# A change to a kernel

A Trainium2 kernel in raw Bass for eight cores. Each change is traced through the code before it is run; then its result is given, and at the end why.

## The inputs

The reference program's inputs, by name, type and shape, before any split over the cores:

~~~text
x: float32 [16, 128, 256]
ctx_512: float32 [16, 128, 64]
L0_xattn_Wc: float32 [256, 256]
L0_xattn_bc: float32 [256]
L0_ffn_gate_w: float32 [8, 256]
L0_ffn_w1: float32 [8, 256, 176]
L0_ffn_w3: float32 [8, 256, 176]
L0_ffn_w2: float32 [8, 176, 256]
L0_ffn_sw1: float32 [256, 352]
L0_ffn_sw3: float32 [256, 352]
L0_ffn_sw2: float32 [352, 256]
L1_ffn_router_w: float32 [256, 32]
L1_ffn_router_bias: float32 [32]
L1_ffn_w_gate: float32 [32, 256, 128]
L1_ffn_w_up: float32 [32, 256, 128]
L1_ffn_w_down: float32 [32, 128, 256]
L1_ffn_sw_gate: float32 [256, 256]
L1_ffn_sw_up: float32 [256, 256]
L1_ffn_sw_down: float32 [256, 256]
L2_xattn_Wq: float32 [256, 256]
L2_xattn_Wkv_expand: float32 [512, 64]
L2_xattn_Wout: float32 [256, 256]
L2_ffn_w_gate_up: float32 [2048, 256]
L2_ffn_w_proj: float32 [256, 1024]
L3_ffn_gate_w: float32 [8, 256]
L3_ffn_gate_bias: float32 [8]
L3_ffn_shared_gw: float32 [704, 256]
L3_ffn_shared_dw: float32 [256, 352]
L3_ffn_up_w: float32 [8, 352, 256]
L3_ffn_down_w: float32 [8, 256, 176]
~~~

## The kernel

This version passes the check below. Parts that the changes do not touch are left out, as marked.

~~~python
from collections import namedtuple
from contextlib import ExitStack
import numpy as np
import concourse.bass as bass
from concourse import mybir
from concourse.alu_op_type import AluOpType as ALU
F32 = mybir.dt.float32
F32R = mybir.dt.float32r
BF16 = mybir.dt.bfloat16
ACT = mybir.ActivationFunctionType
AX = mybir.AxisListType.X
CORES = 8
# ... lines 13 to 32 left out
        self.rows = 3 * d
        self.m = ng * (d + 1)
        self.nk = 4 if own_kv else 1
        self.scale = float(np.float32(1.0) / np.sqrt(np.float32(d)))
        self.unit, self.step = UNITS * index, step
ATT = {
    "A0": Attention("A0", 0, 16, 2, False, "x", False, 0, "A0", 0),
    "A1": Attention("A1", 1, 8, 4, False, "x", True, 2, "A1", 8),
    "A2": Attention("A2", 2, 16, 2, True, "q", False, None, "A2", 24),
    "A3": Attention("A3", 3, 8, 4, False, "x", True, 6, "A1", 32),
}
def order(ng):
    res = [("T", 0, 0), ("K", 3, 0), ("F", 0, 0), ("F", 0, 1), ("T", 1, 0), ("K", 1, 0)]
    res += [e for s in range(2, ng) for e in (("F", 0, s), ("K", 1, 0))] + [("F", 1, 0), ("R", 0, 0), ("K", 1, 0), ("F", 1, 1)]
    for n in range(UNITS):
        beside = [("F", 1, s) for s in range(2, ng)] + [("T", 2, 0)] if n == 0 else []
        beside += [("R", n + 1, 0)] if n + 1 < UNITS else []
        beside += [("F", n + 2, s) for s in range(ng)] + [("T", n + 3, 0)] if n + 2 < UNITS else []
        each = -(-len(beside) // ng)
        for s in range(ng):
            res += [("S", n, s)] + [e for e in beside[s * each:(s + 1) * each] if e[1] < UNITS]
            if s:
                res.append(("P", n, s - 1))
            elif n:
                res.append(("P", n - 1, ng - 1))
            if s == 1 and n:
                res.append(("O", n - 1, 0))
    return res + [("P", UNITS - 1, ng - 1), ("O", UNITS - 1, 0)]
def with_others(stages, others, start, every=1):
    res = []
    for i, e in enumerate(stages):
        j, odd = divmod(i - start, every)
        res += [e] + ([others[j]] if odd == 0 and 0 <= j < len(others) else [])
    return res
def with_quant(stages, chunks, start):
    if not chunks:
        return stages
    n = len(chunks) + 3
    at = [start + round(j * (len(stages) - 1 - start) / n) for j in range(n)]
    res = []
    for i, e in enumerate(stages):
        res.append(e)
        for j in range(n):
            if at[j] == i:
                res += [(q, chunks[j - late], 0) for q, late in (("Qo", 3), ("Qk", 2), ("Qs", 1), ("Qw", 1), ("Qa", 0), ("Qg", 0))
                        if 0 <= j - late < len(chunks)]
    return res
N_GU = KD * 2 * 8 * P
TQ_G = 64
TQ_C = 512
N_TQ = (N_GU + 8 * D) // TQ_C
LOW_BY_DVE = range(4, 6)
H_START, H_EVERY, W_START = 12, 3, 32
TQ_F0, TQ_A1, TQ_F1 = 2, 5, 1
BEFORE_A2 = TQ_F0 + TQ_A1 + TQ_F1
ORDER = {"A0": with_others(with_others(order(2), [("H", i, 0) for i in range(4)] + [("L", 0, 0)] + [("H", i, 0) for i in LOW_BY_DVE],
                                       H_START, H_EVERY), [("W", i, 0) for i in LOW_BY_DVE], W_START, 2),
         "A1": with_others(with_quant(order(4), range(TQ_F0, TQ_F0 + TQ_A1), 4), [("M", 0, 0), ("M", 1, 0)], 8),
         "A2": with_quant(order(2), range(BEFORE_A2, N_TQ), 0), "A3": order(4)}
TURNED = {a: [e[:2] for e in ORDER[a] if e[0] in ("T", "R", "O", "Qs")] for a in ORDER}
EI = 176
SHARED = 2 * EI
HIDDEN = SHARED + 8 * EI
NB8 = -(-HIDDEN // P)
HPAD = NB8 * P
NB32 = 34
NBQ = 8
W_UP, W_DOWN, W_C = KD * P, 2 * KD * P, 2 * KD * P + D
class Experts:
    def __init__(self, blocks, step, w, stats, route):
        self.n, self.step, self.w, self.stats, self.route = blocks, step, w, stats, route
F0 = Experts(NB8, 0, 0, 1, 0)
F1 = Experts(NB32, NB8, NB8, 3, 1)
F2 = Experts(NBQ, NB8 + NB32, None, 5, None)
F3 = Experts(NB8, NB8 + NB32 + NBQ, NB8 + NB32, 7, 2)
FFN = {"F0": F0, "F1": F1, "F2": F2, "F3": F3}
NW = 2 * NB8 + NB32
# ... lines 110 to 121 stand in the diff
LW_C = sum(LIN_N[k] * LIN_K[k] for k in LIN_N)
TURNS = ["wc", "F0", "F1", "wq", "wout", "F2", "F3"]
TURN_LN = {"F0": 1, "F1": 3, "wq": 4, "F2": 5, "F3": 7}
PRODUCTS = ["wc", "F0", "F1", "wq", "wout", "F3"]
ROUTER = {"F0": "gate0", "F1": "router1", "F3": "gate3"}
FIRST_TILE_EARLY = ("F1", "F3")
KEYS1_AT = 3
KEYS2_AT = 4
KEYS2_UNITS = range(KEYS2_AT + 4, KEYS2_AT + 4 + 3 * UNITS, 3)
SEMAPHORES = (
    "ld_x0 ld_x1 ld_c ld_b ld_lw st_out0 st_out1 const ident mask pad lwh lwl chain "
    "bn ag ve rs ep "
    "ln_xn ln_t ln_hi ln_lo ln_mm ln_out wcb "
    "re wgt wts wtt wtk sel sw "
    "kx kt k2 vu kv_t kv_hi kv_lo kv_mm kv_out ku_hi ku ku_t k2own "
    "axn qh qhi qlo tq q1 f mx rq q2 st ex pv ot tb rd on o qpad "
    "w0 w1 w2 w3 whi wlo wlo_dve gate gu sil mul wb ah al dn ones sq ss ms rms acc "
    "ld_q0 ld_q1 group q_w q_g q_a q_sum q_s q_k q_d q_r q_out"
).split()
Semaphores = namedtuple("Semaphores", SEMAPHORES)
QUANT_AT = {F0: (range(KEYS1_AT, KEYS1_AT + 2 * TQ_F0, 2), 0),
            F1: (range(KEYS2_UNITS[-1] + 3, KEYS2_UNITS[-1] + 3 + 4 * TQ_F1, 4), TQ_F0 + TQ_A1)}
QUANT_STEPS = (("Qa", 0), ("Qg", 2), ("Qs", 2), ("Qw", 3), ("Qk", 3), ("Qd", 4), ("Qo", 5))
def ge(eng, semaphore, value):
    if value > 0:
        eng.wait_ge(semaphore, value)
def build(nc, x, ctx, lw, bias_c, bias_r, bias_g, wb, qw, out):
    stack = ExitStack()
    with stack:
        def sb(name, shape, dt=F32, where=stack):
            return where.enter_context(nc.sbuf_tensor(name, shape, dt))
        X = sb("X", [P, NT, D])
        CTX = sb("CTX", [P, NT, CD])
        XN = sb("XN", [P, NT, D])
        AO = sb("AO", [P, NT, D])
        XT = sb("XT", [P, 2, KD, T], F32R)
        LW = sb("LW", [P, 2, LW_C], F32R)
        WS = sb("WS", [P, RAW, W_C])
        WH = sb("WH", [P, RING, W_C], F32R)
        WL = sb("WL", [P, RING, W_C], F32R)
        IDENT = sb("IDENT", [P, P])
        GROUP = sb("GROUP", [P, P], BF16)
        IDENTR = sb("IDENTR", [P, P], F32R)
        MQ = sb("MQ", [P, 4 * P], F32R)
        MK = sb("MK", [P, 4 * P], F32R)
        ONES = sb("ONES", [P, 2])
        ONE_SILU = sb("ONE_SILU", [P, 2])
        BC = sb("BC", [P, D])
        BR = sb("BR", [P, 32])
        BG = sb("BG", [P, 8])
        ST6 = sb("ST6", [P, NT, 6])
        MV = sb("MV", [P, NT, 2])
        VE = sb("VE", [P, NT])
        RS = sb("RS", [P, NT])
        HALF = sb("HALF", [P, NT])
        LG = sb("LG", [P, NT, 32])
        WTS = sb("WTS", [P, NT, 2 * HALF_E], F32R)
        WT = sb("WT", [2 * HALF_E, T], F32R)
        SEL8 = sb("SEL8", [2 * HALF_E, HPAD], F32R)
        SEL32 = sb("SEL32", [2 * HALF_E, HALF_E], F32R)
        RT = [sb(f"RT{i}", [P, NT, 32]) for i in range(3)]
        R8 = [sb(f"R8_{i}", [P, NT, 8]) for i in range(6)]
        R1 = sb("R1", [P, NT])
        RI = sb("RI", [P, NT])
        RD = sb("RD", [P, 2, 16])
        ON = sb("ON", [P, 2, P])
        QX = sb("QX", [P, UNITS, BANK], F32R)
        KS1 = {"A1": sb("KS1_A1", [P, UNITS, 4 * P], F32R)}
        VU = {"A1": sb("VU_A1", [P, UNITS, 4, 36])}
        WQ = sb("WQ", [P, N_GU + NBQ * D], F32R)
        KU = sb("KU", [P, 2, BANK], F32R)
        KK = sb("KK", [P, NT, D])
        KX = KU[:, 0]
        XTC = KU[0:CD, 1].rearrange("p (h t) -> p h t", h=2)
        with ExitStack() as first_keys:
            KS1["A0"] = sb("KS1_A0", [P, UNITS, 2 * P], F32R, first_keys)
            VU["A0"] = sb("VU_A0", [P, UNITS, 2, 34], F32, first_keys)
# ... lines 199 to 215 left out
        S = Semaphores(*(stack.enter_context(nc.semaphore(n)) for n in SEMAPHORES))
# ... lines 217 to 229 left out
        def routed_at(f, i):
            return max(0, i - 2) + {F0: 0, F1: NB8 - 2, F2: 0, F3: NB8 + NB32 - 4}[f]
        def routed(f):
            return f in (F0, F1, F3)
        def down_bank(f, t):
            return B[5][:, bass.ts(t, D)] if f is F1 else B[6 + t][:, 0:D]
# ... lines 236 to 259 left out
        def _(sp):
# ... lines 261 to 276 left out
            for idx in range(RAW, NW):
# ... lines 278 to 282 left out
                for c in range(2, N_TQ):
                    before = c - 2
                    if before < TQ_F0:
                        after = QUANT_AT[F0][0][before] + 3 + AHEAD + RAW
                    elif before < TQ_F0 + TQ_A1:
                        after = F0.n - 1 + AHEAD + RAW
                    elif before < BEFORE_A2:
                        after = F1.w + QUANT_AT[F1][0][before - TQ_F0 - TQ_A1] + 3 + AHEAD + RAW
                    else:
                        after = F1.w + F1.n - 1 + AHEAD + RAW
# ... lines 293 to 300 left out
        def _(pool):
# ... lines 302 to 362 left out
            def split_low(idx):
                pool.wait_ge(S.whi, idx + 1)
                nc.gpsimd.tensor_tensor(WL[:, idx % RING], WS[:, idx % RAW], WH[:, idx % RING].bitcast(F32),
# ... lines 366 to 396 left out
            def early(f):
                for i in range(EARLY):
                    split_low(f.w + AHEAD + i)
            def experts(f):
                for i in range(f.n):
                    ahead = f.w + i + AHEAD
                    if FIRST_SPLIT <= ahead < NW and not (f is not F0 and i < EARLY):
                        split_low(ahead)
                    if f is F1:
# ... lines 406 to 461 left out
        def _(act):
            def split_high(idx):
                act.wait_ge(WSEM[idx % RAW], 16 * (idx // RAW + 1))
                if idx >= RING:
                    act.wait_ge(S.dn, step_of(idx - RING) + 1)
                nc.scalar.copy(WH[:, idx % RING], WS[:, idx % RAW]).then_inc(S.whi, 1)
# ... lines 468 to 514 left out
                    if stage == "T":
                        act.wait_ge(S.tq, u0 + 1)
                        if n >= 2:
                            act.wait_ge(S.f, q0 - a.ng)
                        nc.scalar.copy(QXT1[:, n % 2], B[4 + TURNED[a.name].index(("T", n)) % 2][:]).then_inc(S.q1, 1)
                        if n + 1 < UNITS:
                            query_high(a, xbase, n + 1)
                    if stage == "R":
                        act.wait_ge(S.rq, u0 + 1)
                        if n >= 2:
                            act.wait_ge(S.st, q0 - a.ng)
                        nc.scalar.copy(QXT2[:, n % 2], B[4 + TURNED[a.name].index(("R", n)) % 2][:]).then_inc(S.q2, 1)
                    if stage == "S":
                        act.wait_ge(S.st, q0 + s + 1)
                        ge(act, S.pv, q0 + s - 3)
                        nc.scalar.activation(EX[:, (q0 + s) % 4], B[2 + s % 2][:], ACT.Exp, scale=a.scale).then_inc(S.ex, 1)
                    if stage == "P" and s == a.ng - 1:
                        act.wait_ge(S.pv, q0 + a.ng)
                        if n >= 2:
                            act.wait_ge(S.tb, u0 - 1)
                        nc.scalar.copy(OT[0:a.m, n % 2], B[6 + n % 2][0:a.m]).then_inc(S.ot, 1)
                    quant(stage, n)
                    if stage == "H":
                        split_high(n)
                    if stage == "L":
                        act.wait_ge(S.ld_lw, 16)
                        nc.scalar.copy(LW[:, 0], LWRAW[:]).then_inc(S.lwh, 1)
                    if stage == "M":
                        act.wait_ge(S.mask, 2)
                        nc.scalar.copy((MQ, MK)[n][:], (KK, AO)[n][:].rearrange("p t d -> p (t d)")).then_inc(S.mask, 1)
            def exponentials(f):
                if f is F0:
                    act.wait_ge(S.re, 1)
                    nc.scalar.activation(R8[1][:], R8[0][:], ACT.Exp).then_inc(S.ep, 1)
                else:
                    act.wait_ge(S.ln_out, out_at("F1" if f is F1 else "F3") + 1)
                    n = 32 if f is F1 else 8
                    nc.scalar.activation((RT if f is F1 else R8)[0][:], LG[:, :, 0:n], ACT.Exp).then_inc(S.ep, 1)
            def own_keys(at):
                if at == 0:
                    act.wait_ge(S.kv_t, 1)
                    nc.scalar.copy(XTC[:, 0], B[6][0:CD, 0:T]).then_inc(S.kv_hi, 1)
                if at == 3:
                    a = ATT["A2"]
                    act.wait_ge(S.vu, 3)
                    for t in range(NT):
                        act.wait_ge(S.kv_mm, t + 1)
                        of_v = B[6 + t][:, D:].rearrange("p (u g j d) -> p u g j d", u=2, g=a.ng, j=4)
                        for u in range(2):
                            for g in range(a.ng):
                                c = g * (a.d + 1)
                                nc.scalar.copy(VU["A2"][:, 2 * t + u, 4 * g:4 * g + 4, c:c + a.d], of_v[:, u, g])
                        nc.scalar.copy(KK[:, t], B[6 + t][:, 0:D]).then_inc(S.kv_out, 1)
                if at + KEYS2_AT - 4 in KEYS2_UNITS:
                    n = KEYS2_UNITS.index(at + KEYS2_AT - 4)
                    act.wait_ge(S.ku_t, n + 1)
                    act.wait_ge(S.pad, 3)
                    a = ATT["A2"]
                    for g in range(a.ng):
                        row = slice(g * a.slot, (g + 1) * a.slot)
                        last = nc.scalar.copy(KS2[row, n, :, g], B[6 + n % 2][row].rearrange("p (j k) -> p j k", j=4))
                    last.then_inc(S.k2own, 1)
            def experts(f):
                def silu(i):
                    n = f.step + i
                    act.wait_ge(S.gate, n + 1)
                    ge(act, S.mul, n - 2)
                    nc.scalar.activation(SIL[:, n % 3], B[n % 2][:, 0:T], ACT.Silu).then_inc(S.sil, 1)
                def hidden_high(i):
                    n = f.step + i
                    act.wait_ge(S.mul, n + 1)
                    if f is F2:
                        ge(act, S.ss, i - 1)
                        nc.scalar.activation(SQ[:, i % 2], hidden(n), ACT.Square).then_inc(S.sq, 1)
                    ge(act, S.dn, n - 2)
                    nc.scalar.copy(AH[:, n % 3], hidden(n)).then_inc(S.ah, 1)
                def token_weights():
                    act.wait_ge(S.wtt, f.route + 1)
# ... lines 593 to 611 stand in the diff
            act.wait_ge(S.ident, 1)
            nc.scalar.copy(IDENTR[:], IDENT[:]).then_inc(S.ident, 1)
            attention(ATT["A0"], 0)
            high("wc")
            high("F0")
            exponentials(F0)
            experts(F0)
            early(F1)
            attention(ATT["A1"], UNITS)
            high("F1")
            exponentials(F1)
            experts(F1)
            high("wq")
            early(F3)
            attention(ATT["A2"])
            first_silu()
            high("wout")
            high("F2")
            experts(F2)
            attention(ATT["A3"], 2 * UNITS)
            high("F3")
            exponentials(F3)
            experts(F3)
        @block.vector
        def _(dve):
            linked = [0]
            def link(ins):
                ins.then_inc(S.chain, 1)
                linked[0] += 1
                dve.wait_ge(S.chain, linked[0])
            def stats(k, t):
                n = NT * k + t
                nc.vector.bn_stats(ST6[:, t], X[:, t]).then_inc(S.bn, 1)
                dve.wait_ge(S.bn, n + 1)
                nc.vector.bn_aggr(MV[:, t], ST6[:, t]).then_inc(S.ag, 1)
                dve.wait_ge(S.ag, n + 1)
                nc.vector.tensor_scalar(VE[:, t:t + 1], MV[:, t, 1:2], LN_EPS, None, ALU.add).then_inc(S.ve, 1)
            def normalise(k, t, cols, signal):
                dve.wait_ge(S.rs, NT * k + t + 1)
                nc.vector.tensor_scalar(XN[:, t, cols], X[:, t, cols], MV[:, t, 0:1], RS[:, t:t + 1],
                                        ALU.subtract, ALU.mult).then_inc(signal, 1)
            def keys(name):
                a, j = ATT[name], key_index(name)
                kx = KX.rearrange("p (c s) -> p c s", s=a.slot)
                of_ctx = CTX[:].rearrange("p b (c d) -> p (b c) d", d=a.d)
                dve.wait_ge(S.ld_c, 16)
                ge(dve, S.kt, j)
                nc.vector.memset(kx[:, :, a.rows:].bitcast(F32), -1.0)
                nc.vector.tensor_copy(kx[:, :, a.d:2 * a.d], of_ctx)
                link(nc.vector.tensor_copy(kx[:, :, 0:a.d], of_ctx))
                nc.vector.tensor_tensor(kx[:, :, 2 * a.d:3 * a.d], of_ctx, kx[:, :, 0:a.d].bitcast(F32),
                                        ALU.subtract).then_inc(S.kx, 1)
            def turn(name):
                if name in TURN_LN and name not in FIRST_TILE_EARLY:
                    for t in range(NT):
                        normalise(TURN_LN[name], t, slice(0, D), S.ln_xn)
                for t in range(NT):
                    if name in FIRST_TILE_EARLY and t:
                        normalise(TURN_LN[name], t, slice(0, D), S.ln_xn)
                    dve.wait_ge(S.ln_hi, turn_at(name) + t + 1)
                    hi = XT[:, 0, :, tokens(t)]
                    nc.vector.tensor_tensor(XT[:, 1, :, tokens(t)], turn_bank(name, t)[:, 0:D].rearrange("p (c q) -> p c q", c=KD),
                                            hi.bitcast(F32), ALU.subtract).then_inc(S.ln_lo, 1)
            def product(name, stats_of=None):
                for t in range(NT):
                    dve.wait_ge(S.ln_mm, mm_at(name) + t + 1)
                    got = B[2 + t][:, 0:D]
                    if name == "wq":
                        nc.vector.tensor_copy(AO[:, t], got).then_inc(S.ln_out, 1)
                        continue
                    if name == "wc":
                        dve.wait_ge(S.wcb, t + 1)
                    nc.vector.tensor_tensor(X[:, t], got, X[:, t], ALU.add).then_inc(S.ln_out, 1)
                    dve.wait_ge(S.ln_out, out_at(name) + t + 1)
                    stats(stats_of, t)
            def logits(f):
                name = {F0: "F0", F1: "F1", F3: "F3"}[f]
# ... lines 689 to 692 left out
                nc.vector.tensor_scalar(LG[:, :, 0:n], got, 1.0 if f is F0 else -1.0, None, ALU.mult).then_inc(S.ln_out, 1)
                if f is F0:
# ... lines 695 to 714 left out
            def route_of_8(f, part):
                r0, r1, r5 = R8[0][:], R8[1][:], R8[5][:]
                soft = f is F0
# ... lines 718 to 740 left out
            def weights_in_two(v, at, n):
                high, low = WTS[:, :, at:at + n], WTS[:, :, HALF_E + at:HALF_E + at + n]
                link(nc.vector.tensor_copy(high, v))
                nc.vector.tensor_tensor(low, v, high.bitcast(F32), ALU.subtract).then_inc(S.wgt, 1)
# ... lines 745 to 812 left out
                    dve.wait_ge(S.q_w, c + 1)
                    nc.vector.tensor_tensor(QS[:, k], QK[:, k], QW[:, k], ALU.subtract).then_inc(S.q_d, 1)
                    dve.wait_ge(S.q_d, c + 1)
                    nc.vector.tensor_tensor(QK[:, k], QW[:, k], QS[:, k], ALU.add).then_inc(S.q_r, 1)
            def attention(a, to_stats=None):
                dve.wait_ge(S.qpad, a.index + 1)
                for n in range(2):
                    queries(a, n)
                on = a.index // 2 * UNITS
                for stage, n, s in ORDER[a.name]:
                    u0, q0 = a.unit + n, a.step + n * a.ng
                    if stage == "F":
                        dve.wait_ge(S.f, q0 + s + 1)
                        maxima = slots(QX[:, n], a)[:, :, :, a.rows]
                        jn = 4 // a.ng
                        of_step = B[s % 2][:].rearrange("p (j g k) -> p j g k", j=jn, g=a.ng)
                        maxima = maxima[:, s * jn:(s + 1) * jn]
                        nc.vector.tensor_reduce(maxima, of_step, AX, ALU.max).then_inc(S.mx, 1)
                        if n < 2 and s == a.ng - 1:
                            queries(a, n + 2)
                    if stage == "O":
                        b, cols = n // 2, bass.ts(n % 2, P)
                        if a.to_x and n == 2:
                            dve.wait_ge(S.qhi, a.unit + 2)
                            normalise(to_stats, 0, slice(0, D), S.ln_xn)
                        dve.wait_ge(S.tb, u0 + 1)
                        bank = B[4 + TURNED[a.name].index(("O", n)) % 2]
                        got = bank[:, 0:4 * a.m].rearrange("p (j g c) -> p j g c", j=4, g=a.ng)
                        rd = RD[:, n % 2, 0:4 * a.ng].rearrange("p (j g) -> p j g", j=4)
                        nc.vector.reciprocal(rd, got[:, :, :, a.d]).then_inc(S.rd, 1)
                        dve.wait_ge(S.rd, u0 + 1)
                        dst = ON[:, n % 2] if a.to_x else AO[:, b, cols]
                        done = nc.vector.tensor_tensor(heads(dst, a), got[:, :, :, 0:a.d],
                                                       rd.unsqueeze(3).to_broadcast([P, 4, a.ng, a.d]), ALU.mult)
                        if a.to_x:
                            done.then_inc(S.on, 1)
                            dve.wait_ge(S.on, on + n + 1)
                            done = nc.vector.tensor_tensor(X[:, b, cols], X[:, b, cols], ON[:, n % 2], ALU.add)
                        done.then_inc(S.o, 1)
                        if a.to_x and n % 2:
                            dve.wait_ge(S.o, u0 + 1)
                            stats(to_stats, b)
                    if stage in ("Qs", "Qk"):
                        quant(stage, n, B[4 + TURNED[a.name].index(("Qs", n)) % 2])
                    if stage == "W":
                        dve.wait_ge(S.whi, n + 1)
                        nc.vector.tensor_tensor(WL[:, n % RING], WS[:, n % RAW], WH[:, n % RING].bitcast(F32),
                                                ALU.subtract).then_inc(S.wlo_dve, 1)
            def own_keys():
                dve.wait_ge(S.kv_hi, 1)
                nc.vector.tensor_tensor(XTC[:, 1], B[6][0:CD, 0:T], XTC[:, 0].bitcast(F32), ALU.subtract).then_inc(S.kv_lo, 1)
            def experts(f, to_stats=None):
                def weigh(i):
                    n = f.step + i
                    dve.wait_ge(S.sil, n + 1)
                    dve.wait_ge(S.wb, routed_at(f, i) + 1)
                    nc.vector.tensor_tensor(SIL[:, n % 3], B[4][:, 0:T], SIL[:, n % 3], ALU.mult).then_inc(S.sw, 1)
                def mul(i):
                    n = f.step + i
                    if routed(f) and i >= 2:
                        weigh(i)
                        dve.wait_ge(S.sw, routed_at(f, i) + 1)
                    else:
                        dve.wait_ge(S.sil, n + 1)
                    dve.wait_ge(S.gu, n + 1)
                    ge(dve, S.al, n - 1)
                    nc.vector.tensor_tensor(hidden(n), B[2 + n % 2][:, 0:T], SIL[:, n % 3], ALU.mult).then_inc(S.mul, 1)
                def low(i):
                    n = f.step + i
                    dve.wait_ge(S.ah, n + 1)
                    ge(dve, S.dn, n - 2)
                    nc.vector.tensor_tensor(AL[:, n % 3], hidden(n), AH[:, n % 3].bitcast(F32), ALU.subtract).then_inc(S.al, 1)
                def route(part):
                    if f is F1:
                        route_of_32(f, part)
                    elif f is not F2:
                        route_of_8(f, part)
# ... lines 890 to 912 stand in the diff
                    for t in range(NT):
                        nc.vector.tensor_scalar(R1[:, t:t + 1], B[4 + t][:, 0:1], 1.0 / (f.n * P), RMS_EPS,
                                                ALU.mult, ALU.add).then_inc(S.ms, 1)
                for t in range(NT):
                    at = NT * (F0, F1, F2, F3).index(f) + t
                    if f is F2:
                        dve.wait_ge(S.rms, t + 1)
                        done = nc.vector.scalar_tensor_tensor(out=X[:, t], in0=B[6 + t][:, 0:D], scalar=RI[:, t:t + 1],
                                                              in1=X[:, t], op0=ALU.mult, op1=ALU.add)
                    else:
                        done = nc.vector.tensor_tensor(X[:, t], down_bank(f, t), X[:, t], ALU.add)
                    done.then_inc(S.acc, 1)
                    if to_stats:
                        dve.wait_ge(S.acc, at + 1)
                        stats(to_stats, t)
            nc.vector.memset(XT[:, 0].bitcast(F32), 1.0)
            nc.vector.memset(ONES[:], 1.0).then_inc(S.ones, 1)
            for t in range(NT):
                dve.wait_ge((S.ld_x0, S.ld_x1)[t], 16)
                stats(0, t)
                if t == 0:
                    keys("A0")
            attention(ATT["A0"])
            turn("wc")
            product("wc", 1)
            turn("F0")
            experts(F0, 2)
            attention(ATT["A1"], 3)
            turn("F1")
            experts(F1, 4)
            turn("wq")
            product("wq")
            attention(ATT["A2"])
            turn("wout")
            product("wout", 5)
            turn("F2")
            experts(F2, 6)
            attention(ATT["A3"], 7)
            turn("F3")
            experts(F3)
        @block.tensor
        def _(pe):
            def three(res, l_hi, l_lo, r_hi, r_lo, first=True, last=True, halves=False):
                nc.tensor.matmul(res, l_hi, r_hi, start=first, stop=False, skip_group_check=halves)
                nc.tensor.matmul(res, l_hi, r_lo, start=False, stop=False, skip_group_check=halves)
                return nc.tensor.matmul(res, l_lo, r_hi, start=False, stop=last, skip_group_check=halves)
            def keep_clock(n, bank, by, of):
                for _ in range(n):
                    nc.tensor.matmul(bank[:, 0:of.shape[1]], by, of, start=True, stop=True)
            def keys(name, bank):
                j = key_index(name)
                pe.wait_ge(S.kx, j + 1)
                for n in range(UNITS):
                    last = nc.tensor.transpose(bank[:, tokens(n)], KX[:, tokens(n)].bitcast(F32), IDENT[:])
                last.then_inc(S.kt, 1)
            def turn(name):
                for t in range(NT):
                    if name not in ("wc", "wout") and t == (name in FIRST_TILE_EARLY):
                        keep_clock(IDLE_TURN[name], B[1], IDENTR[:], KS1["A0" if name == "F0" else "A1"][:, 0])
                    if name in TURN_LN:
                        pe.wait_ge(S.ln_xn, xn_at(name) + t + 1)
                        src = XN
                    else:
                        a = ATT["A0" if name == "wc" else "A2"]
                        pe.wait_ge(S.o, a.unit + 2 * t + 2)
                        src = AO
                    for c in range(KD):
                        last = nc.tensor.transpose(turn_bank(name, t)[:, tokens(c)], src[:, t, tokens(c)], IDENT[:])
                    last.then_inc(S.ln_t, 1)
                    if name in FFN and (t == 0 or name == "F2"):
                        keep_clock(2, B[1], IDENTR[:], KS1["A0" if name == "F0" else "A1"][:, 0])
            def router(name):
                n, at = LIN_N[ROUTER[name]], LIN_AT[ROUTER[name]]
                for t in range(NT):
                    res = B[5][:, bass.ts(t, n)]
                    for part in range(2):
                        pe.wait_ge((S.ln_hi, S.ln_lo)[part], turn_at(name) + t + 1)
# ... lines 990 to 1011 left out
            def attention(a):
# ... lines 1013 to 1058 left out
                for stage, n, s in ORDER[a.name]:
# ... lines 1060 to 1063 left out
                    elif stage == "F":
                        for_maxima(n, s)
                    elif stage == "R":
                        pe.wait_ge(S.mx, a.step + (n + 1) * a.ng)
                        queries("R", n, S.rq)
                    elif stage == "S":
# ... lines 1070 to 1073 left out
                    elif stage == "P":
                        values(n, s)
                    elif stage == "Qs":
                        quant(n, turned("Qs", n))
                    elif stage == "K":
                        keep_clock(n, B[3], IDENTR[:], KS1["A1" if a.index else "A0"][:, 0])
                    elif stage == "O":
# ... lines 1081 to 1093 left out
                    for t in range(NT):
                        three(B[6 + t][:], XTC[:, 0, tokens(t)], XTC[:, 1, tokens(t)], LW[0:CD, 0, w],
                              LW[0:CD, 1, w]).then_inc(S.kv_mm, 1)
                if at + KEYS2_AT - 3 in KEYS2_UNITS:
                    n = KEYS2_UNITS.index(at + KEYS2_AT - 3)
                    pe.wait_ge(S.ku, n + 1)
                    pe.wait_ge(S.kv_out, NT)
                    ge(pe, S.k2own, n - 1)
                    for j in range(4):
                        last = nc.tensor.transpose(B[6 + n % 2][:, tokens(j)], KU[:, n % 2, tokens(j)].bitcast(F32), IDENT[:])
                    last.then_inc(S.ku_t, 1)
            def experts(name):
                f = FFN[name]
                def gate_up(i):
                    n = f.step + i
                    if f is F2:
                        pe.wait_ge(S.q_out, N_TQ)
                    else:
                        pe.wait_ge(*low_done(f.w + i))
                        k = (f.w + i) % RING
                    ge(pe, S.sil, n - 1)
                    if i == 0 and f is not F2:
                        router(name)
                    for bank, side, signal in ((B[n % 2], 0, S.gate), (B[2 + n % 2], 1, S.gu)):
                        if side == 1 and routed(f) and i > TURN_AT:
                            weights_to_hidden(i if i > TURN_AT + 1 else TURN_AT)
                        if side == 1:
                            ge(pe, S.al, n - 1)
                        for part in range(2):
                            if i == 0 and side == 0:
                                pe.wait_ge((S.ln_hi, S.ln_lo)[part], turn_at(name) + NT)
                            for c in range(KD):
                                x, first, final = XT[:, part, c], part == 0 and c == 0, part == 1 and c == KD - 1
                                if f is F2:
                                    w = WQ[:, bass.ts((2 * c + side) * NBQ + i, P)]
                                    last = nc.tensor.matmul(bank[:, 0:T], w, x, start=first, stop=final)
                                    continue
                                at = bass.ds(side * W_UP + c * P, P)
                                last = nc.tensor.matmul(bank[:, 0:T], WH[:, k, at], x, start=first, stop=final)
                                if part == 0:
                                    nc.tensor.matmul(bank[:, 0:T], WL[:, k, at], x, start=False, stop=False)
                        last.then_inc(signal, 1)
                def weights_turned():
                    pe.wait_ge(S.wgt, f.route + 1)
                    for t in range(NT):
                        last = nc.tensor.transpose(B[4][0:2 * HALF_E, tokens(t)], WTS[:, t].bitcast(F32), IDENT[:])
                    last.then_inc(S.wtt, 1)
                def weights_to_hidden(i):
                    if i == 2:
                        pe.wait_ge(S.wtk, f.route + 1)
                        pe.wait_ge(S.sel, 4)
                    ge(pe, S.sw, routed_at(f, i))
                    whose = SEL32[:, i - 2:i - 1].to_broadcast([2 * HALF_E, P]) if f is F1 else SEL8[:, bass.ts(i, P)]
                    nc.tensor.matmul(B[4][:, 0:T], whose, WT[:], start=True, stop=True).then_inc(S.wb, 1)
                def down(i):
                    n = f.step + i
                    pe.wait_ge(S.al, n + 1)
                    if f is F1 and i == 0:
                        pe.wait_ge(S.ln_out, out_at("F1") + 1)
                    for t in range(NT):
                        hi, lo = AH[:, n % 3, tokens(t)], AL[:, n % 3, tokens(t)]
                        if f is F2:
                            res, w = B[6 + t][:, 0:D], WQ[:, bass.ds(N_GU + i * D, D)]
                            nc.tensor.matmul(res, hi, w, start=i == 0, stop=False)
                            last = nc.tensor.matmul(res, lo, w, start=False, stop=i == f.n - 1)
                            continue
                        k = (f.w + i) % RING
                        w_hi, w_lo = WH[:, k, W_DOWN:], WL[:, k, W_DOWN:]
                        last = three(down_bank(f, t), hi, lo, w_hi, w_lo, i == 0 and (f is not F1 or t == 0), i == f.n - 1, f is F1)
                    last.then_inc(S.dn, 1)
                def squares(i):
                    pe.wait_ge(S.sq, i + 1)
                    for t in range(NT):
                        last = nc.tensor.matmul(B[4 + t][:, 0:2], SQ[:, i % 2, tokens(t)], ONES[:], start=i == 0, stop=i == f.n - 1)
                    last.then_inc(S.ss, 1)
                if f is F2:
                    keep_clock(2, B[1], IDENTR[:], KS1["A1"][:, 0])
# ... lines 1171 to 1186 stand in the diff
                        if stage == "Qs":
                            if f is F0:
                                pe.wait_ge(S.k2, 2)
                            else:
                                pe.wait_ge(S.k2own, UNITS)
                            ge(pe, S.q_s, c)
                            quant(c, B[5 if f is F0 else 6])
                    if f is F1:
                        own_keys(i - KEYS2_AT)
            pe.wait_ge(S.ones, 1)
            of_ones = XT[:, 0].rearrange("p c t -> p (c t)")
            keep_clock(IDLE_START, B[1], XT[:, 0, 0, 0:P], of_ones)
            pe.wait_ge(S.ident, 2)
            keys("A0", B[0])
            keep_clock(IDLE_KEYS, B[1], XT[:, 0, 0, 0:P], of_ones)
            attention(ATT["A0"])
            turn("wc")
            product("wc")
            turn("F0")
            experts("F0")
            keep_clock(IDLE_ATT, B[1], IDENTR[:], KS1["A1"][:, 0])
            attention(ATT["A1"])
            turn("F1")
            experts("F1")
            turn("wq")
            product("wq")
            pe.wait_ge(S.mask, 4)
            attention(ATT["A2"])
            turn("wout")
            product("wout")
            turn("F2")
            experts("F2")
            keep_clock(IDLE_ATT, B[1], IDENTR[:], KS1["A1"][:, 0])
            attention(ATT["A3"])
            turn("F3")
            experts("F3")
def _tiles(w):
    return w.reshape(-1, P, w.shape[1]).transpose(1, 0, 2)
def _blocks(gate, up, down):
    n = -(-gate.shape[1] // P)
    res = np.zeros((n, P, W_C), np.float32)
    def padded(w):
        full = np.zeros((n * P, D), np.float32)
        full[:w.shape[0]] = w
        return full
    for at, w in ((0, gate), (W_UP, up)):
        sides = padded(w.T).reshape(n, P, KD, P)
        res[:, :, at:at + KD * P] = sides.transpose(0, 3, 2, 1).reshape(n, P, KD * P)
    res[:, :, W_DOWN:] = padded(down).reshape(n, P, D)
    return res
def _wide(w):
    return w.transpose(1, 0, 2).reshape(D, -1)
def layout(i):
    lin = {"gate0": i["L0_ffn_gate_w"].T, "wc": i["L0_xattn_Wc"].T, "router1": i["L1_ffn_router_w"],
           "wq": i["L2_xattn_Wq"].T, "wkv": i["L2_xattn_Wkv_expand"].T, "wout": i["L2_xattn_Wout"].T,
           "gate3": i["L3_ffn_gate_w"].T}
    lw = np.zeros((P, LW_C), np.float32)
    for k, w in lin.items():
        c, n = LIN_AT[k], LIN_N[k] * LIN_K[k]
        if k == "wkv":
            lw[0:CD, c:c + n] = w
        else:
            lw[:, c:c + n] = _tiles(w).reshape(P, n)
    cat = np.concatenate
    w0 = _blocks(cat([i["L0_ffn_sw1"], _wide(i["L0_ffn_w1"])], 1), cat([i["L0_ffn_sw3"], _wide(i["L0_ffn_w3"])], 1),
                 cat([i["L0_ffn_sw2"], i["L0_ffn_w2"].reshape(-1, D)]))
    w1 = _blocks(cat([i["L1_ffn_sw_gate"], _wide(i["L1_ffn_w_gate"])], 1), cat([i["L1_ffn_sw_up"], _wide(i["L1_ffn_w_up"])], 1),
                 cat([i["L1_ffn_sw_down"], i["L1_ffn_w_down"].reshape(-1, D)]))
    e3, s3 = i["L3_ffn_up_w"].transpose(0, 2, 1), i["L3_ffn_shared_gw"].T
    w3 = _blocks(cat([s3[:, SHARED:], _wide(e3[:, :, 0:EI])], 1), cat([s3[:, 0:SHARED], _wide(e3[:, :, EI:])], 1),
                 cat([i["L3_ffn_shared_dw"].T, i["L3_ffn_down_w"].transpose(0, 2, 1).reshape(-1, D)]))
    qw = cat([_tiles(i["L2_ffn_w_gate_up"].T).reshape(P, -1), _tiles(i["L2_ffn_w_proj"].T).reshape(P, -1)], 1)
    return {"lw": lw, "bias_c": i["L0_xattn_bc"], "bias_r": i["L1_ffn_router_bias"], "bias_g": i["L3_ffn_gate_bias"],
            "wb": cat([w0, w1, w3]), "qw": qw}
def kernel(**inputs):
    import concourse.bacc as _bacc
    from concourse.bass_utils import run_bass_kernel_spmd as _run
# ... lines 1264 to 1273 left out
~~~

## The check

Each version is built for the chip and then run in the instruction-level simulator with its race detector on. The run must end, and the outputs must be finite and agree with the reference within bounds. A version can fail by a data race, a semaphore race, a deadlock, NaN or inf, wrong values, a read of memory that it has not written, or a refusal by the build. The simulator fills memory that was never written with NaN and refuses most reads of bytes that still belong to an earlier tile.

## Change 1, to the kernel above

~~~diff
--- before.py
+++ after.py
@@ -110,12 +110,12 @@
 IDLE_START, IDLE_KEYS, IDLE_ATT = 9, 3, 18
 IDLE_TURN = {"F0": 13, "F1": 6, "wq": 13, "F2": 13, "F3": 6}
 RAW, RING = 4, 8
-LAG = 3
+LAG = 2
 AHEAD = RING - LAG - 1
 HALF_E = 32
 TURN_AT = 3
 FIRST_SPLIT = 6
-EARLY = 4
+EARLY = RING - AHEAD
 LIN_N = {"gate0": 8, "wc": 256, "router1": 32, "wq": 256, "wkv": 512, "wout": 256, "gate3": 8}
 LIN_K = {k: 1 if k == "wkv" else KD for k in LIN_N}
 LIN_AT = {k: sum(LIN_N[j] * LIN_K[j] for j in list(LIN_N)[:i]) for i, k in enumerate(LIN_N)}
@@ -593,19 +593,17 @@
                     nc.scalar.copy(WT[:], B[4][0:2 * HALF_E, 0:T]).then_inc(S.wtk, 1)
                 for i in range(f.n):
                     silu(i)
-                    if routed(f) and i == TURN_AT:
+                    if routed(f) and i == 2:
                         token_weights()
-                    if i >= 1:
-                        hidden_high(i - 1)
                     if routed(f) and FIRST_SPLIT <= f.w + i + AHEAD < NW and not (f is not F0 and i < EARLY):
                         split_high(f.w + i + AHEAD)
+                    hidden_high(i)
                     if f is F0 and i == KEYS1_AT:
                         keys("A1", B[5])
                     for stage, c in quant_stages(f, i):
                         quant(stage, c)
                     if f is F1:
                         own_keys(i - KEYS2_AT)
-                hidden_high(f.n - 1)
             def early(f):
                 for i in range(EARLY):
                     split_high(f.w + AHEAD + i)
@@ -890,23 +888,20 @@
                 route(0)
                 for i in range(f.n):
                     mul(i)
+                    low(i)
                     if i == 0:
                         route(1)
                         if f is F1:
                             route(2)
-                    elif not (routed(f) and i == 2):
-                        low(i - 1)
                     if i == 1 and routed(f):
                         for part in range(3, 6) if f is F1 else (2,):
                             route(part)
-                        low(1)
                     if f is F1 and i == KEYS2_AT:
                         own_keys()
                     if f is F0 and i == KEYS1_AT - 1:
                         keys("A1")
                     for stage, c in quant_stages(f, i):
                         quant(stage, c, B[5 if f is F0 else 6])
-                low(f.n - 1)
                 dve.wait_ge(S.dn, f.step + f.n)
                 if f is F2:
                     dve.wait_ge(S.ss, f.n)
@@ -1171,16 +1166,15 @@
                 for i in range(f.n + LAG):
                     if i < f.n:
                         gate_up(i)
+                    if f is F2 and i >= LAG:
+                        squares(i - LAG)
+                    if i >= LAG:
+                        down(i - LAG)
+                    if routed(f) and i == TURN_AT:
+                        weights_turned()
+                        weights_to_hidden(2)
                     if routed(f) and i == TURN_AT + 1:
                         weights_to_hidden(i)
-                    if f is F2 and i >= LAG:
-                        squares(i - LAG)
-                    if i >= LAG and not (routed(f) and i == TURN_AT + 1):
-                        down(i - LAG)
-                    if routed(f) and i == TURN_AT:
-                        down(i + 1 - LAG)
-                        weights_turned()
-                        weights_to_hidden(2)
                     if f is F0 and i == KEYS1_AT:
                         keys("A1", B[5])
                     for stage, c in quant_stages(f, i):
~~~

### Trace

**Step 1, the diff in order.**
- Constants: `LAG` 3→2, so `AHEAD = RING - LAG - 1` goes 4→5, and `EARLY = RING - AHEAD` goes 4→3. These touch the WH/WL ring (8), the WS ring (4), and the quant load positions.
- ACT `experts`: `token_weights()` moves from i == 3 to i == 2. `hidden_high(i)` replaces `hidden_high(i - 1)` and follows `split_high`. The tail call goes. Semaphores wtt, wtk, mul, ah, dn, ss.
- DVE `experts`: `low(i)` directly after `mul(i)`, with the special cases and tail removed. Semaphores ah, al.
- PE `experts`: down(i-2) every trip. At i = 3 it precedes `weights_turned` and `weights_to_hidden(2)`; at i = 4 `weights_to_hidden(4)` follows it. The old extra `down(i + 1 - LAG)` and its skip go.

**Step 2, is every weight block split exactly once?** HIDDEN = 352 + 1408 = 1760, so NB8 = 14. F0.w = 0, F1.w = 14, F3.w = 48, NW = 62. A0's list H splits blocks 0..5.
- F0: i + 5 ≥ 6 from i = 1, giving 6..18 at i = 13. `early(F1)` splits 14 + 5 + {0,1,2} = 19, 20, 21.
- F1 skips i < 3 and starts at 22, ending at 14 + 33 + 5 = 52. `early(F3)` splits 53..55. F3 starts at i = 3 with 56 and ends at i = 8 with 61; `< NW` stops the rest.

There is no gap and no repeat. Pool's `split_low` uses the same conditions.

**Step 3, is a ring slot overwritten while read?** `split_high(idx)` waits `S.dn, step_of(idx - RING) + 1`. At trip i the target i+5 replaces block i-3, whose down is issued in PE trip i-1. That trip does not need ACT's trip i, so the wait is satisfiable. The last early block, 21, replaces 13, F0's last, finished before A1. The low half waits `S.whi`, which comes after the dn wait. Both hazards and progress close.

**Step 4, does moving `token_weights` to ACT trip 2 lock up?** ACT at i = 2: silu(2), then wtt, which PE gives in trip 3. PE before that:
- gate_up(3) waits `S.sil` ≥ n-1, meaning silu(0) and silu(1): done. At side 1, `i > TURN_AT` is false. Then al ≥ n-1, meaning low(1).
- low(1) needs hidden_high(1), in ACT trip 1, which needs mul(1). mul(1) has i < 2 and takes the unweighted branch. Done.
- down(1) wants al for block 1, met. `weights_turned` waits wgt, which the DVE route parts in trips 0 and 1 give.

So wtt fires, ACT copies WT, wtk fires, and `weights_to_hidden(2)` gives the first wb. DVE weigh(2) has sil (silu(2) precedes the copy) and wb; mul(2) has gu(2) from PE trip 2. ACT's hidden_high(2) then completes, and low(2) follows. No cycle.

**Step 5, the next PE trips.**
- Trip 4: gate, then `weights_to_hidden(3)` with sw ≥ 1, i.e. weigh(2), met. al ≥ n-1 means low(2), met. down(2). `weights_to_hidden(4)` waits sw ≥ 2, i.e. weigh(3): silu(3) runs after hidden_high(2), gate 3 is done, and wb 2 was given earlier in this trip.
- Trip 5: `weights_to_hidden(5)` needs weigh(4), which needs wb 3 (end of trip 4) and silu(4). silu(4) sits behind hidden_high(3), which needs mul(3); all are available.
- Trip i: weigh(i-1) and low(i-2) depend only on PE trips up to i-1.
- Tail: i = f.n and f.n+1 run down(f.n-2) and down(f.n-1).

Each down runs once, from trip 2 on, and wb covers 2..f.n-1 once. B[4] is overwritten only after sw.

**Step 6, do buffers of depth 2 and 3 still hold?** AH and AL use n % 3, and both writers wait `S.dn, n - 2`, so down(n-3) is finished. SIL uses n % 3 and waits mul ≥ n-2. hidden(n) is defined in left-out lines; mul waits al ≥ n-1, so low(n-2) is over, as an alternating pair needs, and hidden_high(n-2) precedes that low through ah. Gate_up's up bank has the same al wait. The TensorE page says matmuls complete in program order, so a dn count names its block soundly.

Does low(i) straight after mul(i) rest on same-engine order? The Trainium skill's VectorE page warns that such a read is unsafe without a semaphore. Here low waits `S.ah, n + 1`, and that copy waited mul ≥ n+1: ordered.

**Step 7, F2's squares.** hidden_high(i) waits ss ≥ i-1, so squares(i-2), which PE issues in trip i after gate_up(i). gate_up(i) asks only for low(i-2), whose hidden_high asked for squares(i-4), in trip i-2. squares(i-2) needs sq i-1, from hidden_high(i-2). At i = 2: squares(0), hidden_high(2) then passes. SQ's two slots are protected; no cycle.

**Step 8, keys and quant inside the loops.**
- F0: DVE writes kx at i = 2 after low(2). PE's `keys` in trip 3 stands after `weights_to_hidden(2)`, so low(2) can finish first. ACT's `keys("A1", B[5])` at i = 3 now stands behind hidden_high(3), which needs mul(3), hence PE trip 4's wb. PE trip 4 has no wait on these keys. The first Qs is trip 5, waiting k2 ≥ 2. How `keys` raises k2 is left out, but its predecessors are reachable.
- F1: ACT own_keys(0) at i = 4 stands behind hidden_high(4), whose wb(4) comes in PE trip 4 before PE's own_keys. DVE's own_keys waits kv_hi from that ACT trip. PE's own wait lines for early `at` are left out.
- F1's down(0), now in trip 2, writes B[5] where the router's logits were, but waits `S.ln_out, out_at("F1") + 1`, so the DVE read is over.

**Step 9, the loads.** `after` grows by 1 with AHEAD: the F0 chunk positions are 15 and 17, the A1 chunks 22, the F1 chunk 14 + 20 + 3 + 9 = 46 (UNITS taken as 4; its definition is left out), the A2 chunks 56. Would SP block a needed weight behind an attention chunk? The early splits need only 19..21, and loading 22 needs slot 18 freed, which happens in F0's trip 13. F1 needs 22 at i = 3 and 23 afterwards, when A1 is over. For F3: early up to 55, load 56 uses 52's slot, freed in F1's trip 33. This is consistent. The exact waits at lines 278 to 300 are left out.

**Step 10, weighing.** No data race, count mismatch or cycle stands in the printed lines. The riskiest new access is ACT's WT copy from B[4] at trip 2, together with the hidden_high(i) behind it; it is closed by `weights_turned(); weights_to_hidden(2)` standing in PE trip 3 with only low(1) and silu(1) required before it. Remaining doubt lies in left-out Pool, SP and quant waits. The forecast is that the version passes.

Verdict before the run: it passes the check (chance of passing: 84 in 100).

### Result

The version passed the check.

## Why change 1 passed

A near version failed with a data race:

~~~text
PsumBankConflict: PSUM bank conflict (core 0): DVE READ(B4) and the earlier PE WRITE(B4) both use PSUM bank 4, partitions 0-31, and nothing orders them: the earlier instruction is PE instruction #236 and engine DVE is only synchronized with PE instructions through #229.
Prior Instruction I-3346 :  PE Matmult wait:S[sw]>=2 out=[dt.float32@B4_set:[[512, 128], [1, 256]]] in=[dt.float32r@WT_set:[[256, 64], [1, 256]], dt.float32r@SEL8_set+512:[[1792, 64], [1, 128]]] start_tensor_calc=True stop_tensor_calc=True tile_size=(64, 128) tile_position=(0, 0)  update:S[wb]++1
[cut]
~~~

From that version to this one:

~~~diff
--- before.py
+++ after.py
@@ -1167,6 +1167,4 @@
                     if i < f.n:
                         gate_up(i)
-                    if routed(f) and i == TURN_AT + 1:
-                        weights_to_hidden(i)
                     if f is F2 and i >= LAG:
                         squares(i - LAG)
~~~

The delicate place is bank 4. Each `weights_to_hidden` overwrites `B[4][:, 0:T]` and raises `wb`, and `weigh(i)` reads the bank after `S.wb, routed_at(f, i) + 1`. The rule is in the code: a count names a block only if each block's product is issued once.

In this version it is. Block 2 comes in trip 3, blocks 3 and 4 in trip 4, and each later block in its own `gate_up`. Before each overwrite of an earlier block's product, `ge(pe, S.sw, routed_at(f, i))` makes PE wait until the previous block's weigh has read the bank.

The near version also held `weights_to_hidden(i)` right after `gate_up(i)`, so block 4 was issued twice. The message's matmul fits: `SEL8_set+512` is block 4 and `S[sw]>=2` is its wait. In F0, `weigh(4)` waits for `wb` 3, which the first copy supplies. The second copy has the same `sw` wait, already met, so nothing orders it against that read. The ids likely show the two copies: #229, then down(2)'s six matmuls, then #236. Removing the early lines restores one increment per block. The PSUM page says two engines on one bank and quadrant collide, so DVE must not read during the write.

On a chip. No chip run of this version is shown, and a pass in the simulator leaves that open.

The trace in hindsight. The forecast was right. Step 5 decided it: "wb covers 2..f.n-1 once", with its remark on the `sw` wait. That remark, "only after sw", is too broad: `weights_turned` also writes B[4] and has no `sw` wait, and block 2's product is held by `wtk`.

Of three other side remarks, the first is loose and the next two are false. Step 2, Pool "uses the same conditions": ACT's test also has `routed(f)`, Pool's does not, though the blocks chosen for F0, F1 and F3 are the same and F2 has no `w`. Step 7, "asks only for low(i-2)": F2's `gate_up` also waits `S.q_out` and `S.sil`. Step 10, "only low(1) and silu(1) required": `weights_turned` also waits `S.wgt`. None alters the verdict.

The other numbers recount correctly. Steps 3, 6, 8 and 9 rested partly on left-out lines (`step_of`, `hidden`, `keys`, load waits). The pass settles for the simulator that these lines bring no fault it detects.

To carry over. When a change moves a producer that raises a counting semaphore inside a pipelined loop, list each trip's issues and check that every block is produced exactly once; a repeated producer lets the consumer's wait pass on the first copy.
